# Score tiles computed in pairs, with the row-maximum term as four 32-row matmuls fed from a second copy of the staged maxima

A Trainium2 kernel in raw Bass, reviewed for correctness before it was run.

## The reference

~~~python
import numpy as np
import jax
import jax.numpy as jnp
def _softmax(x, axis=-1):
    return jax.nn.softmax(x, axis=axis)
def _gelu(x):
    return jax.nn.gelu(x, approximate=True)
def _silu(x):
    return jax.nn.silu(x)
def _sigmoid(x):
    return jax.nn.sigmoid(x)
def _layernorm(x, axis=-1, eps=1e-05):
    m = jnp.mean(x, axis=axis, keepdims=True)
    v = jnp.var(x, axis=axis, keepdims=True)
    return (x - m) / jnp.sqrt(v + eps)
def _scatter_add(tgt, idx, src, axis=0):
    return tgt.at[idx].add(src)
def _segment_sum(src, seg, n):
    return jax.ops.segment_sum(src, seg, n)
kernel_name = 'mk_conv_seq_d2_conv_nchw128_r2_a7c1d2'
def setup_inputs(seed: int=0):
    np.random.seed(seed)
    _w = jnp.asarray
    def _rec_inputs():
        import jax
        import jax.numpy as jnp
        _gk = jax.random.key(seed)
        x = -0.0005207 + 1.001 * jax.random.normal(jax.random.fold_in(_gk, 1), (4, 64, 32, 32), jnp.float32)
        return x
    x = _rec_inputs()
    def _L0_conv_setup():
        import jax, jax.numpy as jnp
        import numpy as np
        EPS = 1e-05
        GROUPS = 32
        def group_norm(x, w, b):
            B, C, H, W = x.shape
            g = x.reshape(B, GROUPS, C // GROUPS, H, W)
            mean = g.mean(axis=(2, 3, 4), keepdims=True)
            var = g.var(axis=(2, 3, 4), keepdims=True)
            g = (g - mean) * jax.lax.rsqrt(var + EPS)
            g = g.reshape(B, C, H, W)
            return g * w[None, :, None, None] + b[None, :, None, None]
        key = jax.random.key(seed)
        ks = jax.random.split(key, 8)
        B, C, H, W = (4, 64, 32, 32)
        s = 1.0 / np.sqrt(C)
        return {'x': jax.random.normal(ks[0], (B, C, H, W), jnp.float32), 'norm_w': jax.random.normal(ks[1], (C,), jnp.float32), 'norm_b': jax.random.normal(ks[2], (C,), jnp.float32), 'Wq': jax.random.normal(ks[3], (C, C), jnp.float32) * s, 'bq': jnp.zeros((C,), jnp.float32), 'Wk': jax.random.normal(ks[4], (C, C), jnp.float32) * s, 'bk': jnp.zeros((C,), jnp.float32), 'Wv': jax.random.normal(ks[5], (C, C), jnp.float32) * s, 'bv': jnp.zeros((C,), jnp.float32), 'Wo': jax.random.normal(ks[6], (C, C), jnp.float32) * s, 'bo': jnp.zeros((C,), jnp.float32)}
    _L0_conv_all = _L0_conv_setup()
    _L0_conv_in = {k: v for k, v in _L0_conv_all.items() if k in ('norm_w', 'norm_b', 'Wq', 'bq', 'Wk', 'bk', 'Wv', 'bv', 'Wo', 'bo')}
    del _L0_conv_all
    def _L1_conv_setup():
        import jax, jax.numpy as jnp
        import numpy as np
        C = 64
        NUM_GROUPS = 32
        EPS = 1e-06
        def group_norm(x, gamma, beta):
            N, Cc, H, W = x.shape
            xg = x.reshape(N, NUM_GROUPS, -1)
            mean = xg.mean(axis=-1, keepdims=True)
            var = ((xg - mean) ** 2).mean(axis=-1, keepdims=True)
            xn = ((xg - mean) * jax.lax.rsqrt(var + EPS)).reshape(N, Cc, H, W)
            return xn * gamma[None, :, None, None] + beta[None, :, None, None]
        def conv1x1(x, w, b):
            return jnp.einsum('nchw,oc->nohw', x, w) + b[None, :, None, None]
        key = jax.random.key(seed)
        ks = jax.random.split(key, 11)
        s = 1.0 / np.sqrt(C)
        return {'x': jax.random.normal(ks[0], (4, C, 32, 32), dtype=jnp.float32), 'gamma': jnp.ones((C,), jnp.float32), 'beta': jnp.zeros((C,), jnp.float32), 'wq': jax.random.normal(ks[1], (C, C), jnp.float32) * s, 'bq': jnp.zeros((C,), jnp.float32), 'wk': jax.random.normal(ks[2], (C, C), jnp.float32) * s, 'bk': jnp.zeros((C,), jnp.float32), 'wv': jax.random.normal(ks[3], (C, C), jnp.float32) * s, 'bv': jnp.zeros((C,), jnp.float32), 'wo': jax.random.normal(ks[4], (C, C), jnp.float32) * s, 'bo': jnp.zeros((C,), jnp.float32)}
    _L1_conv_all = _L1_conv_setup()
    _L1_conv_in = {k: v for k, v in _L1_conv_all.items() if k in ('gamma', 'beta', 'wq', 'bq', 'wk', 'bk', 'wv', 'bv', 'wo', 'bo')}
    del _L1_conv_all
    return {'x': x, 'L0_conv_norm_w': _L0_conv_in['norm_w'], 'L0_conv_norm_b': _L0_conv_in['norm_b'], 'L0_conv_Wq': _L0_conv_in['Wq'], 'L0_conv_bq': _L0_conv_in['bq'], 'L0_conv_Wk': _L0_conv_in['Wk'], 'L0_conv_bk': _L0_conv_in['bk'], 'L0_conv_Wv': _L0_conv_in['Wv'], 'L0_conv_bv': _L0_conv_in['bv'], 'L0_conv_Wo': _L0_conv_in['Wo'], 'L0_conv_bo': _L0_conv_in['bo'], 'L1_conv_gamma': _L1_conv_in['gamma'], 'L1_conv_beta': _L1_conv_in['beta'], 'L1_conv_wq': _L1_conv_in['wq'], 'L1_conv_bq': _L1_conv_in['bq'], 'L1_conv_wk': _L1_conv_in['wk'], 'L1_conv_bk': _L1_conv_in['bk'], 'L1_conv_wv': _L1_conv_in['wv'], 'L1_conv_bv': _L1_conv_in['bv'], 'L1_conv_wo': _L1_conv_in['wo'], 'L1_conv_bo': _L1_conv_in['bo']}
def reference(x, L0_conv_norm_w, L0_conv_norm_b, L0_conv_Wq, L0_conv_bq, L0_conv_Wk, L0_conv_bk, L0_conv_Wv, L0_conv_bv, L0_conv_Wo, L0_conv_bo, L1_conv_gamma, L1_conv_beta, L1_conv_wq, L1_conv_bq, L1_conv_wk, L1_conv_bk, L1_conv_wv, L1_conv_bv, L1_conv_wo, L1_conv_bo):
    import jax
    import jax.numpy as jnp
    def _L0_conv_ref(x, norm_w, norm_b, Wq, bq, Wk, bk, Wv, bv, Wo, bo):
        import jax, jax.numpy as jnp
        import numpy as np
        EPS = 1e-05
        GROUPS = 32
        def group_norm(x, w, b):
            B, C, H, W = x.shape
            g = x.reshape(B, GROUPS, C // GROUPS, H, W)
            mean = g.mean(axis=(2, 3, 4), keepdims=True)
            var = g.var(axis=(2, 3, 4), keepdims=True)
            g = (g - mean) * jax.lax.rsqrt(var + EPS)
            g = g.reshape(B, C, H, W)
            return g * w[None, :, None, None] + b[None, :, None, None]
        B, C, H, W = x.shape
        h = group_norm(x, norm_w, norm_b)
        h = h.transpose(0, 2, 3, 1)
        q = jnp.einsum('bhwc,cd->bhwd', h, Wq) + bq
        k = jnp.einsum('bhwc,cd->bhwd', h, Wk) + bk
        v = jnp.einsum('bhwc,cd->bhwd', h, Wv) + bv
        N = H * W
        qf = q.reshape(B, N, C)
        kf = k.reshape(B, N, C)
        vf = v.reshape(B, N, C)
        scores = jnp.einsum('bnc,bmc->bnm', qf, kf) * C ** (-0.5)
        attn = jax.nn.softmax(scores, axis=-1)
        o = jnp.einsum('bnm,bmc->bnc', attn, vf)
        o = jnp.einsum('bnc,cd->bnd', o, Wo) + bo
        o = o.reshape(B, H, W, C).transpose(0, 3, 1, 2)
        return x + o
    def _L1_conv_ref(x, gamma, beta, wq, bq, wk, bk, wv, bv, wo, bo):
        import jax, jax.numpy as jnp
        import numpy as np
        C = 64
        NUM_GROUPS = 32
        EPS = 1e-06
        def group_norm(x, gamma, beta):
            N, Cc, H, W = x.shape
            xg = x.reshape(N, NUM_GROUPS, -1)
            mean = xg.mean(axis=-1, keepdims=True)
            var = ((xg - mean) ** 2).mean(axis=-1, keepdims=True)
            xn = ((xg - mean) * jax.lax.rsqrt(var + EPS)).reshape(N, Cc, H, W)
            return xn * gamma[None, :, None, None] + beta[None, :, None, None]
        def conv1x1(x, w, b):
            return jnp.einsum('nchw,oc->nohw', x, w) + b[None, :, None, None]
        N, Cc, H, W = x.shape
        L = H * W
        xn = group_norm(x, gamma, beta)
        q = conv1x1(xn, wq, bq).reshape(N, Cc, L)
        k = conv1x1(xn, wk, bk).reshape(N, Cc, L)
        v = conv1x1(xn, wv, bv).reshape(N, Cc, L)
        scale = 1.0 / jnp.sqrt(jnp.asarray(Cc, x.dtype))
        scores = jnp.einsum('ncl,ncm->nlm', q, k) * scale
        weights = jax.nn.softmax(scores, axis=-1)
        attn = jnp.einsum('nlm,ncm->ncl', weights, v).reshape(N, Cc, H, W)
        return x + conv1x1(attn, wo, bo)
    def _gn(v, G=32, eps=1e-05):
        B_, C_, H_, W_ = v.shape
        g = v.reshape(B_, G, C_ // G, H_, W_)
        m = jnp.mean(g, axis=(2, 3, 4), keepdims=True)
        s = jnp.var(g, axis=(2, 3, 4), keepdims=True)
        return ((g - m) / jnp.sqrt(s + eps)).reshape(v.shape)
    def _ln_c(v, eps=1e-06):
        m = jnp.mean(v, axis=1, keepdims=True)
        s = jnp.var(v, axis=1, keepdims=True)
        return (v - m) / jnp.sqrt(s + eps)
    def _ln_t(v, eps=1e-05):
        m = jnp.mean(v, axis=-1, keepdims=True)
        s = jnp.var(v, axis=-1, keepdims=True)
        return (v - m) / jnp.sqrt(s + eps)
    def _to_tokens(v):
        B_, C_, H_, W_ = v.shape
        return v.reshape(B_, C_, H_ * W_).transpose(0, 2, 1)
    def _from_tokens(t, like):
        B_, C_, H_, W_ = like.shape
        return t.transpose(0, 2, 1).reshape(B_, C_, H_, W_)
    x = _L0_conv_ref(x, L0_conv_norm_w, L0_conv_norm_b, L0_conv_Wq, L0_conv_bq, L0_conv_Wk, L0_conv_bk, L0_conv_Wv, L0_conv_bv, L0_conv_Wo, L0_conv_bo)
    x = _L1_conv_ref(x, L1_conv_gamma, L1_conv_beta, L1_conv_wq, L1_conv_bq, L1_conv_wk, L1_conv_bk, L1_conv_wv, L1_conv_bv, L1_conv_wo, L1_conv_bo)
    return x
_drawn_inputs = setup_inputs
def setup_inputs(seed=0):
    import zlib
    import numpy as np
    out = dict(_drawn_inputs(seed))
    spreads = {'L0_conv_bq': (0.0, 0.389),
     'L0_conv_bk': (0.0, 0.8),
     'L0_conv_bv': (0.0, 0.1),
     'L0_conv_bo': (0.0, 0.1),
     'L1_conv_gamma': (1.0, 0.2),
     'L1_conv_beta': (0.0, 0.1),
     'L1_conv_bq': (0.0, 0.8),
     'L1_conv_bk': (0.0, 0.8),
     'L1_conv_bv': (0.0, 0.1),
     'L1_conv_bo': (0.0, 0.1)}
    factors = {}
    for name, (base, spread) in spreads.items():
        noise = np.random.default_rng([zlib.crc32(name.encode()), seed]).standard_normal(out[name].shape)
        drawn = base * np.exp(spread * noise) if base else spread * noise
        out[name] = jnp.asarray(drawn.astype(out[name].dtype))
    for name, factor in factors.items():
        out[name] = (out[name] * factor).astype(out[name].dtype)
    return out
~~~

## The kernel before

This version passed the check below.

~~~python
from contextlib import ExitStack
import concourse.bass as bass
from concourse import mybir
ALU = mybir.AluOpType
ACT = mybir.ActivationFunctionType
AX = mybir.AxisListType
F32 = mybir.dt.float32
F32R = mybir.dt.float32r
P = 128
C = P // 2
WA = WB = 0
WQ, WK = WA, WA + C
NORM_W, NORM_B, BIAS_QK = P, P + 1, P + 2
VAL_T = P + 3
OUT_W = VAL_T + P
BIAS_O, BIAS_V = OUT_W + P, OUT_W + P + 1
LAYER_COLS = OUT_W + P + 2
EPS = (1e-5, 1e-6)
LAYERS = 2
RING = 3
LEAD = 2
EARLY = 3
CHUNKS = 4
def attention_pair(nc, x, layer_params, consts, out):
    B, _, HALF = x.shape
    N = 2 * HALF
    TILES = N // P
    UNITS = LAYERS * B
    ADDS = TILES - 1
    SCALE = float(C) ** -0.5
    JS = HALF // P
    GN = 7
    STATS = 6
    QUAD = P // 4
    IN_PLACE = list(range(32))
    PAIRED = [lane ^ 1 for lane in IN_PLACE]
    with ExitStack() as ctx:
        def sb(name, shape, dt=F32):
            return ctx.enter_context(nc.sbuf_tensor(name, shape, dt))
        def psum(name, shape):
            return ctx.enter_context(nc.psum_tensor(name, shape, F32))
        def sem(name):
            return ctx.enter_context(nc.semaphore(name))
        xs = sb("xs", [P, (LAYERS + 1) * B * HALF])
        layer = [sb(f"layer{n}", [P, LAYER_COLS]) for n in range(LAYERS)]
        wvo = [sb(f"wvo{n}", [P, P]) for n in range(LAYERS)]
        out_const = [sb(f"out_const{n}", [P, 1]) for n in range(LAYERS)]
        bias_q = [sb(f"bias_q{n}", [P, 1]) for n in range(LAYERS)]
        bias_k = [sb(f"bias_k{n}", [P, 1]) for n in range(LAYERS)]
        ident = sb("ident", [P, P])
        ones = sb("ones", [P, C])
        ones_r = sb("ones_r", [P, P], F32R)
        minus_half = sb("minus_half", [P, 1])
        spread = [sb(f"spread{n}", [P, P]) for n in range(2)]
        stats = sb("stats", [P, 4 * STATS])
        group = sb("group", [P, 2])
        neg_mean = sb("neg_mean", [P, 1])
        var_eps = sb("var_eps", [P, 1])
        rstd = sb("rstd", [P, 1])
        gain = sb("gain", [P, 1])
        shift = sb("shift", [P, 1])
        h = sb("h", [P, HALF])
        q_hi = [sb(f"q_hi{b}", [P, HALF], F32R) for b in range(RING)]
        q_lo = [sb(f"q_lo{b}", [P, HALF], F32R) for b in range(RING)]
        keys = [sb(f"keys{b}", [P, 2 * N], F32R) for b in range(RING)]
        q_row = [sb(f"q_row{b}", [P, HALF], F32R) for b in range(2)]
        vals = [sb(f"vals{b}", [P, HALF]) for b in range(RING)]
        neg_part = [sb(f"neg_part{b}", [P, 2 * TILES]) for b in range(2)]
        neg_max = [sb(f"neg_max{b}", [P, TILES]) for b in range(2)]
        max_rows = sb("max_rows", [TILES, P], F32R)
        probs = [sb(f"probs{t}", [P, N]) for t in range(TILES)]
        prob_sum = [sb(f"prob_sum{b}", [P, N]) for b in range(2)]
        attn = [sb(f"attn{b}", [P, HALF]) for b in range(2)]
        rden = sb("rden", [P, HALF])
        last_rden = sb("last_rden", [P, HALF // 2])
        ps_scores = [psum(f"ps_scores{b}", [P, N]) for b in range(2)]
        ps_max = psum("ps_max", [P, N])
        ps_attn = psum("ps_attn", [P, HALF])
        ps_misc = psum("ps_misc", [P, HALF])
        x_in = [sem(f"x_in{b}") for b in range(B)]
        params_in = [sem(f"params_in{n}") for n in range(LAYERS)]
        consts_in = sem("consts_in")
        ones_set = sem("ones_set")
        half_set = sem("half_set")
        spread_set = sem("spread_set")
        spread_mm = sem("spread_mm")
        spread_copied = sem("spread_copied")
        ones_r_set = sem("ones_r_set")
        wvo_zero = sem("wvo_zero")
        rows_zero = sem("rows_zero")
        biases_set = sem("biases_set")
        setup_mm = sem("setup_mm")
        setup_done = sem("setup_done")
        gn_step = sem("gn_step")
        var_ready = sem("var_ready")
        rstd_ready = sem("rstd_ready")
        h_ready = sem("h_ready")
        proj_mm = sem("proj_mm")
        q_hi_done = sem("q_hi_done")
        k_hi_done = sem("k_hi_done")
        q_lo_done = sem("q_lo_done")
        k_lo_done = sem("k_lo_done")
        v_mm = sem("v_mm")
        v_copied = sem("v_copied")
        x_biased = sem("x_biased")
        full_done = sem("full_done")
        k_hi_swapped = [sem(f"k_hi_swapped{b}") for b in range(RING)]
        k_lo_swapped = [sem(f"k_lo_swapped{b}") for b in range(RING)]
        max_mm = sem("max_mm")
        max_done = sem("max_done")
        max_ready = sem("max_ready")
        max_turned = sem("max_turned")
        max_staged = sem("max_staged")
        row_in = [sem(f"row_in{b}") for b in range(2)]
        scores_mm = sem("scores_mm")
        exp_done = sem("exp_done")
        pv_mm = sem("pv_mm")
        added = sem("added")
        late_added = sem("late_added")
        den_mm = sem("den_mm")
        attn_copied = sem("attn_copied")
        rden_done = sem("rden_done")
        normed = sem("normed")
        final_done = sem("final_done")
        last_normed = sem("last_normed")
        last_final = sem("last_final")
        stored = sem("stored")
        full_q, full_k = attn
        LAST = UNITS - 1
        LATE = prob_sum[(LAST + 1) % 2]
        def slot(unit):
            return slice(unit * HALF, (unit + 1) * HALF)
        def chunk(c):
            return slice(c * HALF // CHUNKS, (c + 1) * HALF // CHUNKS)
        def last_half(part):
            at = (LAST + B) * HALF + part * HALF // 2
            return slice(at, at + HALF // 2)
        def halves():
            return (slice(0, HALF), slice(HALF, N))
        def last_swap(unit):
            return 32 * (unit // RING + 1)
        def last_row(unit):
            return 16 * (unit // 2 + 1)
        block = ctx.enter_context(nc.Block())
        @block.sync
        def _(sp):
            for b in range(B):
                sp.dma_start(xs[:, slot(b)], x[b]).then_inc(x_in[b], 16)
            def swap_k_hi(u):
                t = keys[u % RING]
                sp.wait_ge(k_hi_done, u + 1)
                sp.dma_start(t[0:C, N:N + HALF].bitcast(F32), t[C:P, 0:HALF].bitcast(F32)).then_inc(k_hi_swapped[u % RING], 16)
                sp.dma_start(t[C:P, N:N + HALF].bitcast(F32), t[0:C, 0:HALF].bitcast(F32)).then_inc(k_hi_swapped[u % RING], 16)
            def swap_k_lo(u):
                t = keys[u % RING]
                sp.wait_ge(k_lo_done, u + 1)
                sp.dma_start(t[0:C, N + HALF:2 * N].bitcast(F32), t[C:P, HALF:N].bitcast(F32)).then_inc(k_lo_swapped[u % RING], 16)
                sp.dma_start(t[C:P, N + HALF:2 * N].bitcast(F32), t[0:C, HALF:N].bitcast(F32)).then_inc(k_lo_swapped[u % RING], 16)
            def place_rows(u):
                sp.wait_ge(max_staged, u + 1)
                if u < 2:
                    sp.wait_ge(rows_zero, u + 1)
                rows = q_row[u % 2][0:P:C, :].bitcast(F32).rearrange("p (t n) -> p t n", t=JS)
                sp.dma_start(rows, max_rows[:, :].bitcast(F32)).then_inc(row_in[u % 2], 16)
            def store(image):
                unit = UNITS - B + image
                sp.wait_ge(final_done, unit + 1)
                sp.dma_start(out[image], xs[:, slot(unit + B)]).then_inc(stored, 16)
            swap_k_hi(0)
            swap_k_lo(0)
            swap_k_hi(1)
            place_rows(0)
            swap_k_lo(1)
            for w in range(UNITS):
                if w + 2 < UNITS:
                    swap_k_hi(w + 2)
                    swap_k_lo(w + 2)
                if w + 1 < UNITS:
                    place_rows(w + 1)
                if w > B:
                    store(w - 1 - B)
            sp.wait_ge(last_final, 1)
            sp.dma_start(out[B - 1, :, 0:HALF // 2], xs[:, last_half(0)]).then_inc(stored, 16)
            sp.wait_ge(stored, 16 * (B + 1))
        @block.gpsimd
        def _(pool):
            pool.memset(ones[:, :], 1.0).then_inc(ones_set, 1)
            pool.memset(minus_half[:, :], -0.5).then_inc(half_set, 1)
            for n in range(LAYERS):
                pool.memset(wvo[n][:, :], 0.0).then_inc(wvo_zero, 1)
            pool.memset(ones_r[:, :].bitcast(F32), 1.0).then_inc(ones_r_set, 1)
            def root(u):
                pool.wait_ge(var_ready, u + 1)
                pool.tensor_tensor(rstd[:, :], var_eps[:, :], minus_half[:, :], ALU.pow).then_inc(rstd_ready, 1)
            def add(u, t):
                pool.wait_ge(exp_done, TILES * u + t + 1)
                if t == 1:
                    if u >= 2:
                        pool.wait_ge(den_mm, u - 1)
                    first = probs[0]
                else:
                    pool.wait_ge(added, ADDS * u + t - 1)
                    first = prob_sum[u % 2]
                pool.tensor_tensor(prob_sum[u % 2][:, :], first[:, :], probs[t][:, :], ALU.add).then_inc(added, 1)
            def finish(u):
                pool.wait_ge(rden_done, CHUNKS * (u + 1))
                pool.wait_ge(attn_copied, u + 1)
                a = attn[u % 2]
                pool.tensor_tensor(a[:, :], a[:, :], rden[:, :], ALU.mult).then_inc(normed, 1)
                pool.wait_ge(normed, u + 1)
                pool.wait_ge(x_biased, u + 1)
                pool.tensor_tensor(xs[:, slot(u + B)], a[:, :], xs[:, slot(u)], ALU.add).then_inc(final_done, 1)
            def lows(u):
                pool.wait_ge(q_hi_done, u + 1)
                pool.wait_ge(full_done, 2 * u + 1)
                pool.tensor_tensor(q_lo[u][:, :], full_q[:, :], q_hi[u][:, :].bitcast(F32),
                                   ALU.subtract).then_inc(q_lo_done, 1)
                pool.wait_ge(k_hi_done, u + 1)
                pool.wait_ge(full_done, 2 * u + 2)
                pool.tensor_tensor(keys[u][:, HALF:N], full_k[:, :], keys[u][:, 0:HALF].bitcast(F32),
                                   ALU.subtract).then_inc(k_lo_done, 1)
            pool.wait_ge(half_set, 1)
            root(0)
            for b in range(2):
                pool.memset(q_row[b][:, :].bitcast(F32), 0.0).then_inc(rows_zero, 1)
            root(1)
            lows(0)
            lows(1)
            root(2)
            for w in range(UNITS):
                for t in range(1, TILES if w < LAST else EARLY):
                    if t == 4 and 0 < w < LAST - 1:
                        finish(w - 1)
                    if t == TILES - 1 and w + 3 < UNITS:
                        root(w + 3)
                    add(w, t)
        @block.scalar
        def _(act):
            for n in range(LAYERS):
                act.dma_start(layer[n][:, :], layer_params[n]).then_inc(params_in[n], 16)
            act.dma_start(ident[:, :], consts[:, 0:P]).then_inc(consts_in, 16)
            def spread_biases(n):
                act.wait_ge(params_in[n], 16)
                for rows in (slice(0, C), slice(C, P)):
                    act.activation(bias_q[n][rows, :], layer[n][0:C, BIAS_QK:BIAS_QK + 1], ACT.Copy)
                    mm = act.activation(bias_k[n][rows, :], layer[n][C:P, BIAS_QK:BIAS_QK + 1], ACT.Copy)
                mm.then_inc(biases_set, 1)
            def apply_norm(u):
                act.wait_ge(gn_step, GN * u + 7)
                if u:
                    act.wait_ge(v_mm, u)
                act.activation(h[:, :], xs[:, slot(u)], ACT.Identity, bias=shift[:, :],
                               scale=gain[:, :]).then_inc(h_ready, 1)
            def high_q(u):
                act.wait_ge(biases_set, u // B + 1)
                act.wait_ge(proj_mm, u + 1)
                act.activation(q_hi[u % RING][:, 0:HALF], ps_scores[0][:, 0:HALF], ACT.Identity,
                               bias=bias_q[u // B][:, :]).then_inc(q_hi_done, 1)
            def high_k(u):
                act.activation(keys[u % RING][:, 0:HALF], ps_scores[0][:, HALF:N], ACT.Identity,
                               bias=bias_k[u // B][:, :]).then_inc(k_hi_done, 1)
            def copy_v(u):
                act.wait_ge(v_mm, u + 1)
                v = vals[u % RING][:, :]
                if u < 2:
                    act.activation(v.rearrange("p (n j c) -> p j n c", n=2, j=JS),
                                   ps_misc[:, :].rearrange("p (j n c) -> p j n c", j=JS, n=2), ACT.Copy).then_inc(v_copied, 1)
                else:
                    act.activation(v.rearrange("p (n m) -> p n m", n=2),
                                   ps_scores[1][:, :].rearrange("p (n m) -> p n m", n=2)[:, :, 0:JS * C],
                                   ACT.Copy).then_inc(v_copied, 1)
            def bias_x(u):
                act.wait_ge(setup_done, u // B + 1)
                act.wait_ge(h_ready, u + 1)
                act.activation(xs[:, slot(u)], xs[:, slot(u)], ACT.Identity,
                               bias=out_const[u // B][:, :]).then_inc(x_biased, 1)
            def stage_max(u):
                if u:
                    act.wait_ge(row_in[(u - 1) % 2], last_row(u - 1))
                act.wait_ge(max_turned, u + 1)
                act.activation(max_rows[:, :], ps_misc[0:TILES, 0:P], ACT.Copy).then_inc(max_staged, 1)
            def exp(u, t):
                act.wait_ge(scores_mm, TILES * u + t + 1)
                if u:
                    act.wait_ge(pv_mm, TILES * (u - 1) + t + 1)
                    act.wait_ge(added, ADDS * (u - 1) + max(t, 1))
                act.activation(probs[t][:, :], ps_scores[t % 2][:, :], ACT.Exp, scale=SCALE).then_inc(exp_done, 1)
            def set_spread():
                act.wait_ge(ones_set, 1)
                for n in range(2):
                    for half in range(2):
                        row = half * C + n * QUAD
                        act.activation(spread[n][:, half * C:(half + 1) * C], ones[:, :], ACT.Copy,
                                       scale=ident[:, row:row + 1]).then_inc(spread_set, 1)
            def copy_spread():
                act.wait_ge(spread_mm, 1)
                act.wait_ge(normed, LAST - 1)
                act.activation(attn[LAST % 2][:, :], ps_max[:, 0:HALF], ACT.Copy).then_inc(spread_copied, 1)
            def copy_attn(u):
                act.wait_ge(pv_mm, TILES * (u + 1))
                if u >= 2:
                    act.wait_ge(normed, u - 1)
                else:
                    act.wait_ge(k_lo_done, 2)
                act.activation(attn[u % 2][:, :], ps_attn[:, :], ACT.Copy).then_inc(attn_copied, 1)
            def full(u):
                act.wait_ge(q_hi_done, u + 1)
                if u:
                    act.wait_ge(q_lo_done, u)
                act.activation(full_q[:, :], ps_scores[0][:, 0:HALF], ACT.Identity,
                               bias=bias_q[u // B][:, :]).then_inc(full_done, 1)
                if u:
                    act.wait_ge(k_lo_done, u)
                act.activation(full_k[:, :], ps_scores[0][:, HALF:N], ACT.Identity,
                               bias=bias_k[u // B][:, :]).then_inc(full_done, 1)
            def setup(n):
                act.wait_ge(setup_mm, n + 1)
                act.wait_ge(wvo_zero, n + 1)
                for half in range(2):
                    rows = slice(half * C, half * C + C)
                    act.activation(wvo[n][rows, half * C:half * C + C], ps_attn[rows, 0:C], ACT.Copy)
                act.activation(out_const[n][:, :], ps_attn[:, C:C + 1], ACT.Identity,
                               bias=layer[n][:, BIAS_O:BIAS_O + 1]).then_inc(setup_done, 1)
            def affine(u):
                p = layer[u // B]
                act.wait_ge(rstd_ready, u + 1)
                act.activation(gain[:, :], rstd[:, :], ACT.Copy,
                               scale=p[:, NORM_W:NORM_W + 1]).then_inc(gn_step, 1)
                act.wait_ge(gn_step, GN * u + 6)
                act.activation(shift[:, :], neg_mean[:, :], ACT.Identity, scale=gain[:, :],
                               bias=p[:, NORM_B:NORM_B + 1]).then_inc(gn_step, 1)
            spread_biases(0)
            setup(0)
            apply_norm(0)
            act.wait_ge(proj_mm, 1)
            high_k(0)
            full(0)
            affine(1)
            apply_norm(1)
            copy_v(0)
            high_q(1)
            high_k(1)
            full(1)
            copy_v(1)
            bias_x(0)
            bias_x(1)
            spread_biases(1)
            stage_max(0)
            setup(1)
            for w in range(UNITS):
                prep = w + 2 < UNITS
                exp(w, 0)
                exp(w, 1)
                if w:
                    copy_attn(w - 1)
                if prep:
                    apply_norm(w + 2)
                exp(w, 2)
                exp(w, 3)
                if prep:
                    high_q(w + 2)
                    high_k(w + 2)
                    copy_v(w + 2)
                exp(w, 4)
                exp(w, 5)
                if prep:
                    bias_x(w + 2)
                if w + 1 < UNITS:
                    stage_max(w + 1)
                else:
                    set_spread()
                exp(w, 6)
                exp(w, 7)
            copy_spread()
            act.wait_ge(last_final, 2)
            act.dma_start(out[B - 1, :, HALF // 2:HALF], xs[:, last_half(1)]).then_inc(stored, 16)
        @block.vector
        def _(dve):
            def gn_group(u):
                base = GN * u
                if u:
                    dve.wait_ge(gn_step, base)
                    dve.wait_ge(rstd_ready, u)
                dve.bn_stats(stats[:, 0:STATS], xs[:, slot(u)]).then_inc(gn_step, 1)
                dve.wait_ge(gn_step, base + 1)
                dve.stream_shuffle(stats[:, STATS:2 * STATS], stats[:, 0:STATS], PAIRED).then_inc(gn_step, 1)
                dve.wait_ge(gn_step, base + 2)
                dve.stream_shuffle(stats[0:C, 2 * STATS:4 * STATS], stats[C:P, 0:2 * STATS], IN_PLACE)
                dve.stream_shuffle(stats[C:P, 2 * STATS:4 * STATS], stats[0:C, 0:2 * STATS], IN_PLACE).then_inc(gn_step, 1)
                dve.wait_ge(gn_step, base + 3)
                dve.bn_aggr(group[:, :], stats[:, :]).then_inc(gn_step, 1)
                dve.wait_ge(gn_step, base + 4)
                dve.tensor_scalar(var_eps[:, :], group[:, 1:2], EPS[u // B], None, ALU.add).then_inc(var_ready, 1)
                dve.tensor_scalar(neg_mean[:, :], group[:, 0:1], -1.0, None, ALU.mult).then_inc(gn_step, 1)
            def gn_affine(u):
                base = GN * u
                p = layer[u // B]
                dve.wait_ge(rstd_ready, u + 1)
                if u:
                    dve.wait_ge(h_ready, u)
                dve.tensor_scalar(gain[:, :], rstd[:, :], p[:, NORM_W:NORM_W + 1], None, ALU.mult).then_inc(gn_step, 1)
                dve.wait_ge(gn_step, base + 6)
                dve.tensor_scalar(shift[:, :], neg_mean[:, :], gain[:, :], p[:, NORM_B:NORM_B + 1],
                                  ALU.mult, ALU.add).then_inc(gn_step, 1)
            def low_q(u):
                dve.wait_ge(q_hi_done, u + 1)
                dve.scalar_tensor_tensor(out=q_lo[u % RING][:, :], in0=ps_scores[0][:, 0:HALF],
                                         scalar=bias_q[u // B][:, :],
                                         in1=q_hi[u % RING][:, 0:HALF].bitcast(F32),
                                         op0=ALU.add, op1=ALU.subtract).then_inc(q_lo_done, 1)
            def low_k(u):
                dve.wait_ge(k_hi_done, u + 1)
                dve.scalar_tensor_tensor(out=keys[u % RING][:, HALF:N], in0=ps_scores[0][:, HALF:N],
                                         scalar=bias_k[u // B][:, :],
                                         in1=keys[u % RING][:, 0:HALF].bitcast(F32),
                                         op0=ALU.add, op1=ALU.subtract).then_inc(k_lo_done, 1)
            def row_max(u, t, ps=ps_max):
                block_, j = divmod(t, JS)
                at = block_ * TILES + j
                dve.wait_ge(max_mm, TILES * u + t + 1)
                dve.tensor_reduce(neg_part[u % 2][:, at:at + JS + 1:JS],
                                  ps[:, :].rearrange("p (h n) -> p h n", h=2), AX.X, ALU.max,
                                  negate=True).then_inc(max_done, 1)
                if t == TILES - 1:
                    dve.wait_ge(max_done, TILES * (u + 1))
                    if u >= 2:
                        dve.wait_ge(max_turned, u - 1)
                    dve.tensor_reduce(neg_max[u % 2][:, :],
                                      neg_part[u % 2][:, :].rearrange("p (b t) -> p t b", b=2), AX.X,
                                      ALU.min).then_inc(max_ready, 1)
            def reciprocal(u, c):
                if c == 0:
                    dve.wait_ge(den_mm, u + 1)
                    if u:
                        dve.wait_ge(normed, u)
                dve.reciprocal(rden[:, chunk(c)], ps_misc[:, chunk(c)]).then_inc(rden_done, 1)
            def finish(u):
                a = attn[u % 2]
                dve.wait_ge(attn_copied, u + 1)
                dve.wait_ge(rden_done, CHUNKS * (u + 1))
                dve.tensor_tensor(a[:, :], a[:, :], rden[:, :], ALU.mult).then_inc(normed, 1)
                dve.wait_ge(normed, u + 1)
                dve.wait_ge(x_biased, u + 1)
                dve.tensor_tensor(xs[:, slot(u + B)], a[:, :], xs[:, slot(u)], ALU.add).then_inc(final_done, 1)
            def add_late(t):
                dve.wait_ge(exp_done, TILES * LAST + t + 1)
                if t == EARLY:
                    dve.wait_ge(den_mm, LAST)
                    dve.wait_ge(added, ADDS * LAST + EARLY - 1)
                    first = prob_sum[LAST % 2]
                else:
                    dve.wait_ge(late_added, t - EARLY)
                    first = LATE
                dve.tensor_tensor(LATE[:, :], first[:, :], probs[t][:, :], ALU.add).then_inc(late_added, 1)
            dve.wait_ge(x_in[0], 16)
            gn_group(0)
            dve.wait_ge(params_in[0], 16)
            gn_affine(0)
            dve.wait_ge(x_in[1], 16)
            gn_group(1)
            dve.wait_ge(biases_set, 1)
            dve.wait_ge(proj_mm, 1)
            dve.tensor_scalar(q_hi[0][:, :], ps_scores[0][:, 0:HALF], bias_q[0][:, :], None,
                              ALU.add).then_inc(q_hi_done, 1)
            for t in range(TILES):
                row_max(0, t, (ps_max, ps_scores[1])[t % 2])
            row_max(1, 0, ps_max)
            row_max(1, 1, ps_scores[1])
            dve.wait_ge(x_in[2], 16)
            gn_group(2)
            for b in range(3, B):
                dve.wait_ge(x_in[b], 16)
            for w in range(UNITS):
                prep = w + 2 < UNITS
                nxt = w + 1 < UNITS
                if nxt:
                    row_max(w + 1, 2)
                if prep and not w:
                    gn_affine(w + 2)
                if nxt:
                    row_max(w + 1, 3)
                if prep and w:
                    gn_affine(w + 2)
                if nxt:
                    row_max(w + 1, 4)
                if nxt:
                    row_max(w + 1, 5)
                if w:
                    reciprocal(w - 1, 0)
                    reciprocal(w - 1, 1)
                if prep:
                    low_q(w + 2)
                    low_k(w + 2)
                elif nxt:
                    row_max(w + 1, 6)
                if w:
                    reciprocal(w - 1, 2)
                    reciprocal(w - 1, 3)
                if prep:
                    row_max(w + 1, 6)
                if nxt:
                    row_max(w + 1, 7)
                if w == LAST - 1:
                    finish(w - 1)
                if prep:
                    row_max(w + 2, 0)
                    row_max(w + 2, 1)
                if w + 3 < UNITS:
                    if w + 3 >= B:
                        dve.wait_ge(final_done, w + 3 - B + 1)
                    gn_group(w + 3)
                if w == LAST:
                    for t in range(EARLY, TILES - 1):
                        add_late(t)
            dve.wait_ge(den_mm, UNITS)
            dve.wait_ge(rden_done, CHUNKS * LAST)
            for c in range(2):
                cols = chunk(c)
                dve.reciprocal(last_rden[:, cols], ps_misc[:, cols]).then_inc(rden_done, 1)
            finish(LAST - 1)
            dve.wait_ge(normed, LAST)
            dve.wait_ge(spread_copied, 1)
            dve.wait_ge(pv_mm, TILES * UNITS)
            dve.wait_ge(x_biased, UNITS)
            for part in range(2):
                cols = slice(part * HALF // 2, (part + 1) * HALF // 2)
                dve.tensor_tensor(rden[:, cols], ps_attn[:, cols], attn[LAST % 2][:, cols], ALU.mult).then_inc(last_normed, 1)
                dve.wait_ge(last_normed, part + 1)
                dve.tensor_tensor(xs[:, last_half(part)], rden[:, cols],
                                  xs[:, LAST * HALF + cols.start:LAST * HALF + cols.stop],
                                  ALU.add).then_inc(last_final, 1)
        @block.tensor
        def _(pe):
            def keep_warm(times, ps=ps_scores[1]):
                for _ in range(times):
                    pe.matmul(ps[0:C, 0:C], ones[:, :], ones[:, :], start=True, stop=True)
            def project(u):
                p = layer[u // B]
                pe.wait_ge(h_ready, u + 1)
                first, second = slice(0, C), slice(C, P)
                q, k = ps_scores[0][:, 0:HALF], ps_scores[0][:, HALF:N]
                pe.matmul(q[first, :], p[first, WQ:WQ + C], h[first, :], start=True, stop=True)
                pe.matmul(q[second, :], p[second, WQ:WQ + C], h[second, :], start=True, stop=True)
                pe.matmul(k[second, :], p[first, WK:WK + C], h[first, :], start=True, stop=True)
                pe.matmul(k[first, :], p[second, WK:WK + C], h[second, :], start=True, stop=True).then_inc(proj_mm, 1)
            def project_v(u):
                ps, v = ps_scores[1], wvo[u // B]
                for j in range(JS):
                    cols, at = slice(j * P, (j + 1) * P), j * C
                    if u < 2:
                        mm = pe.matmul(ps_misc[:, cols], h[:, cols], v[:, :], start=True, stop=True)
                    else:
                        pe.matmul(ps[:, at:at + C], h[0:C, cols], v[0:C, 0:C], start=True, stop=True)
                        mm = pe.matmul(ps[:, HALF + at:HALF + at + C], h[C:P, cols], v[C:P, C:P], start=True, stop=True)
                mm.then_inc(v_mm, 1)
            def max_scores(u, t, ps=ps_max):
                block_, j = divmod(t, JS)
                q, k = q_hi[u % RING], keys[u % RING]
                if t == 0:
                    pe.wait_ge(q_hi_done, u + 1)
                    pe.wait_ge(k_hi_done, u + 1)
                elif t == JS:
                    pe.wait_ge(k_hi_swapped[u % RING], last_swap(u))
                mine, cols = slice(j * P, (j + 1) * P), slice(block_ * N, block_ * N + HALF)
                pe.matmul(ps[:, 0:HALF], q[0:C, mine], k[0:C, cols], start=True, stop=True)
                pe.matmul(ps[:, HALF:N], q[C:P, mine], k[C:P, cols], start=True, stop=True).then_inc(max_mm, 1)
            def turn_max(u):
                pe.wait_ge(max_ready, u + 1)
                pe.transpose(ps_misc[0:TILES, 0:P], neg_max[u % 2][:, :], ident[:, :]).then_inc(max_turned, 1)
            def scores(u, t):
                q, ql, k, row = q_hi[u % RING], q_lo[u % RING], keys[u % RING], q_row[u % 2]
                if t == 0:
                    pe.wait_ge(k_lo_swapped[u % RING], last_swap(u))
                    pe.wait_ge(q_lo_done, u + 1)
                g = TILES * u + t
                if g >= 2:
                    pe.wait_ge(exp_done, g - 1)
                ps = ps_scores[t % 2]
                n, j = divmod(t, JS)
                a, b = (1 - n) * N + j * P, n * N + j * P
                top, low = slice(0, C), slice(C, P)
                left, right = ps[:, 0:HALF], ps[:, HALF:N]
                pe.matmul(left, k[top, a:a + P], q[top, 0:HALF], start=True, stop=False)
                pe.matmul(right, k[low, b:b + P], q[low, 0:HALF], start=True, stop=False)
                pe.matmul(left, k[top, a:a + P], ql[top, :], start=False, stop=False)
                pe.matmul(right, k[low, b:b + P], ql[low, :], start=False, stop=False)
                pe.matmul(left, k[top, a + HALF:a + HALF + P], q[top, 0:HALF], start=False, stop=False)
                pe.matmul(right, k[low, b + HALF:b + HALF + P], q[low, 0:HALF], start=False, stop=False)
                if t == 0:
                    pe.wait_ge(row_in[u % 2], last_row(u))
                pe.matmul(left, ones_r[top, :], row[top, :], start=False, stop=True)
                pe.matmul(right, ones_r[low, :], row[low, :], start=False, stop=True).then_inc(scores_mm, 1)
            def values(u, t):
                if t == 0:
                    pe.wait_ge(v_copied, u + 1)
                    if u:
                        pe.wait_ge(attn_copied, u)
                pe.wait_ge(exp_done, TILES * u + t + 1)
                n, j = divmod(t, JS)
                v = vals[u % RING][:, n * JS * C + j * C:n * JS * C + (j + 1) * C]
                for half, cols in enumerate(halves()):
                    mm = pe.matmul(ps_attn[half * C:(half + 1) * C, :], v, probs[t][:, cols],
                                   start=(t == 0), stop=(t == TILES - 1))
                mm.then_inc(pv_mm, 1)
            def denominators(u):
                pe.wait_ge(added, ADDS * (u + 1))
                for half, cols in enumerate(halves()):
                    mm = pe.matmul(ps_misc[half * C:(half + 1) * C, :], ones[:, :], prob_sum[u % 2][:, cols],
                                   start=True, stop=True)
                mm.then_inc(den_mm, 1)
            def denominators_last(part):
                if part == 0:
                    pe.wait_ge(rden_done, CHUNKS * LAST)
                    pe.wait_ge(exp_done, TILES * UNITS)
                else:
                    pe.wait_ge(late_added, TILES - 1 - EARLY)
                summed = (probs[TILES - 1], LATE)[part]
                for q in range(4):
                    cols = slice(q * HALF // 2, (q + 1) * HALF // 2)
                    mm = pe.matmul(ps_misc[q * QUAD:(q + 1) * QUAD, 0:HALF // 2], ones[:, 0:QUAD], summed[:, cols],
                                   start=(part == 0), stop=(part == 1))
                if part == 1:
                    mm.then_inc(den_mm, 1)
            def spread_reciprocals():
                pe.wait_ge(spread_set, 4)
                pe.wait_ge(rden_done, CHUNKS * LAST + 2)
                for n in range(2):
                    mm = pe.matmul(ps_max[:, n * HALF // 2:(n + 1) * HALF // 2], spread[n][:, :], last_rden[:, :],
                                   start=True, stop=True)
                mm.then_inc(spread_mm, 1)
            def setup(n):
                p = layer[n]
                pe.wait_ge(params_in[n], 16)
                if n:
                    pe.wait_ge(setup_done, n)
                pe.matmul(ps_attn[:, 0:C], p[0:C, VAL_T:VAL_T + P], p[0:C, OUT_W:OUT_W + C], start=True, stop=True)
                pe.matmul(ps_attn[:, C:C + 1], p[0:C, OUT_W:OUT_W + P], p[0:C, BIAS_V:BIAS_V + 1],
                          start=True, stop=True).then_inc(setup_mm, 1)
            pe.wait_ge(ones_set, 1)
            keep_warm(20)
            setup(0)
            keep_warm(12)
            project(0)
            keep_warm(5)
            max_scores(0, 0, ps_max)
            max_scores(0, 1, ps_scores[1])
            pe.wait_ge(setup_done, 1)
            project_v(0)
            pe.wait_ge(max_done, 1)
            max_scores(0, 2, ps_max)
            keep_warm(4, ps_attn)
            pe.wait_ge(full_done, 2)
            project(1)
            pe.wait_ge(max_done, 2)
            max_scores(0, 3, ps_scores[1])
            pe.wait_ge(max_done, 3)
            max_scores(0, 4, ps_max)
            pe.wait_ge(v_copied, 1)
            project_v(1)
            for t in range(5, TILES):
                pe.wait_ge(max_done, t - 1)
                max_scores(0, t, (ps_max, ps_scores[1])[t % 2])
                keep_warm(6, ps_attn)
            pe.wait_ge(max_done, TILES - 1)
            max_scores(1, 0, ps_max)
            pe.wait_ge(v_copied, 2)
            setup(1)
            pe.wait_ge(consts_in, 16)
            turn_max(0)
            pe.wait_ge(max_done, TILES)
            max_scores(1, 1, ps_scores[1])
            pe.wait_ge(setup_done, 2)
            keep_warm(12, ps_attn)
            pe.wait_ge(ones_r_set, 1)
            pe.wait_ge(full_done, 4)
            for w in range(UNITS):
                prep = w + 2 < UNITS
                nxt = w + 1 < UNITS
                def next_max(m):
                    if m < TILES and nxt:
                        pe.wait_ge(max_done, TILES * (w + 1) + m)
                        max_scores(w + 1, m)
                    elif m >= TILES and prep:
                        pe.wait_ge(max_done, TILES * (w + 2) + m - TILES)
                        max_scores(w + 2, m - TILES)
                if w:
                    next_max(2)
                scores(w, 0)
                if w == 0:
                    next_max(2)
                scores(w, 1)
                next_max(3)
                if w:
                    values(w - 1, 6)
                    values(w - 1, 7)
                next_max(4)
                scores(w, 2)
                scores(w, 3)
                next_max(5)
                if w:
                    pe.wait_ge(max_staged, w + 1)
                    denominators(w - 1)
                if prep:
                    pe.wait_ge(exp_done, TILES * w + 3)
                    project(w + 2)
                    pe.wait_ge(exp_done, TILES * w + 4)
                    project_v(w + 2)
                values(w, 0)
                values(w, 1)
                next_max(6)
                if prep:
                    pe.wait_ge(q_lo_done, w + 3)
                    pe.wait_ge(k_lo_done, w + 3)
                scores(w, 4)
                if prep:
                    pe.wait_ge(v_copied, w + 3)
                scores(w, 5)
                next_max(7)
                values(w, 2)
                values(w, 3)
                if nxt:
                    if w:
                        pe.wait_ge(rden_done, CHUNKS * w)
                    else:
                        pe.wait_ge(max_staged, 1)
                    turn_max(w + 1)
                next_max(8)
                scores(w, 6)
                scores(w, 7)
                next_max(9)
                if w < LAST:
                    values(w, 4)
                    values(w, 5)
            values(LAST, 4)
            denominators_last(0)
            denominators_last(1)
            values(LAST, 5)
            values(LAST, 6)
            spread_reciprocals()
            values(LAST, 7)
def pack_layer(np, wq, wk, bq, bk, v_rows, o_cols, bv, bo, norm_w, norm_b):
    C = wq.shape[0]
    p = np.zeros((P, LAYER_COLS), wq.dtype)
    for half, at in enumerate((WA, WB)):
        rows = slice(half * C, half * C + C)
        p[rows, at:at + C] = wq
        p[rows, at + C:at + P] = wk
        p[rows, NORM_W] = norm_w
        p[rows, NORM_B] = norm_b
        p[rows, BIAS_QK] = (bq, bk)[half]
        p[rows, BIAS_O] = bo
        p[0:C, VAL_T + half * C:VAL_T + half * C + C] = v_rows
        p[0:C, OUT_W + half * C:OUT_W + half * C + C] = o_cols
    p[0:C, BIAS_V] = bv
    return p
def kernel(**inputs):
    import numpy as np
    import concourse.bacc as bacc
    from concourse.bass_utils import run_bass_kernel_spmd
    a = {k: np.asarray(v) for k, v in inputs.items()}
    x = a["x"]
    B, C, H, W = x.shape
    half = H * W // 2
    xh = np.ascontiguousarray(x.reshape(B, C, 2, half).transpose(0, 2, 1, 3).reshape(B, 2 * C, half))
    g0 = lambda n: a["L0_conv_" + n]
    g1 = lambda n: a["L1_conv_" + n]
    layers = np.stack([
        pack_layer(np, g0("Wq"), g0("Wk"), g0("bq"), g0("bk"), g0("Wv").T, g0("Wo"), g0("bv"), g0("bo"),
                   g0("norm_w"), g0("norm_b")),
        pack_layer(np, g1("wq").T, g1("wk").T, g1("bq"), g1("bk"), g1("wv"), g1("wo").T, g1("bv"), g1("bo"),
                   g1("gamma"), g1("beta")),
    ])
    per_group = C // 32
    group = np.arange(P) % C // per_group
    consts = np.concatenate([np.eye(P), (group[:, None] == group[None, :]) / (4 * per_group)], 1).astype(np.float32)
    nc = bacc.Bacc("TRN2", target_bir_lowering=False, num_devices=1)
    arrays = {"x_dram": xh, "layers_dram": layers, "consts_dram": consts}
    aps = [nc.dram_tensor(k, v.shape, F32, kind="ExternalInput").ap() for k, v in arrays.items()]
    out = nc.dram_tensor("out_dram", xh.shape, F32, kind="ExternalOutput").ap()
    attention_pair(nc, *aps, out)
    r = run_bass_kernel_spmd(nc, [arrays], core_ids=[0])
    got = r.results[0]["out_dram"]
    return got.reshape(B, 2, C, half).transpose(0, 2, 1, 3).reshape(B, C, H, W)
~~~

## The change

The change merges each even score tile with the odd tile after it, so that the four matmuls adding the negated row maxima stand together and each use a different 32-row strip of the PE array. Even tiles take the maxima as their last accumulation step, and odd tiles take them as their first. The staged maxima are therefore placed twice in `q_row`, at partitions 0/64 and 32/96. The aim is to let the four short-contraction matmuls overlap instead of running as two pairs of 64-row matmuls.

~~~diff
--- before.py
+++ after.py
@@ -139,9 +139,9 @@
             return (slice(0, HALF), slice(HALF, N))
         def last_swap(unit):
             return 32 * (unit // RING + 1)
         def last_row(unit):
-            return 16 * (unit // 2 + 1)
+            return 32 * (unit // 2 + 1)
         block = ctx.enter_context(nc.Block())
         @block.sync
         def _(sp):
             for b in range(B):
@@ -159,10 +159,11 @@
             def place_rows(u):
                 sp.wait_ge(max_staged, u + 1)
                 if u < 2:
                     sp.wait_ge(rows_zero, u + 1)
-                rows = q_row[u % 2][0:P:C, :].bitcast(F32).rearrange("p (t n) -> p t n", t=JS)
-                sp.dma_start(rows, max_rows[:, :].bitcast(F32)).then_inc(row_in[u % 2], 16)
+                for first in (0, QUAD):
+                    rows = q_row[u % 2][first:P:C, :].bitcast(F32).rearrange("p (t n) -> p t n", t=JS)
+                    sp.dma_start(rows, max_rows[:, :].bitcast(F32)).then_inc(row_in[u % 2], 16)
             def store(image):
                 unit = UNITS - B + image
                 sp.wait_ge(final_done, unit + 1)
                 sp.dma_start(out[image], xs[:, slot(unit + B)]).then_inc(stored, 16)
@@ -566,31 +567,42 @@
                 pe.matmul(ps[:, HALF:N], q[C:P, mine], k[C:P, cols], start=True, stop=True).then_inc(max_mm, 1)
             def turn_max(u):
                 pe.wait_ge(max_ready, u + 1)
                 pe.transpose(ps_misc[0:TILES, 0:P], neg_max[u % 2][:, :], ident[:, :]).then_inc(max_turned, 1)
-            def scores(u, t):
-                q, ql, k, row = q_hi[u % RING], q_lo[u % RING], keys[u % RING], q_row[u % 2]
+            def products(u, t):
+                q, ql, k = q_hi[u % RING], q_lo[u % RING], keys[u % RING]
                 if t == 0:
                     pe.wait_ge(k_lo_swapped[u % RING], last_swap(u))
                     pe.wait_ge(q_lo_done, u + 1)
-                g = TILES * u + t
-                if g >= 2:
-                    pe.wait_ge(exp_done, g - 1)
                 ps = ps_scores[t % 2]
                 n, j = divmod(t, JS)
                 a, b = (1 - n) * N + j * P, n * N + j * P
                 top, low = slice(0, C), slice(C, P)
                 left, right = ps[:, 0:HALF], ps[:, HALF:N]
-                pe.matmul(left, k[top, a:a + P], q[top, 0:HALF], start=True, stop=False)
-                pe.matmul(right, k[low, b:b + P], q[low, 0:HALF], start=True, stop=False)
+                opens, closes = t % 2 == 0, t % 2 == 1
+                pe.matmul(left, k[top, a:a + P], q[top, 0:HALF], start=opens, stop=False)
+                pe.matmul(right, k[low, b:b + P], q[low, 0:HALF], start=opens, stop=False)
                 pe.matmul(left, k[top, a:a + P], ql[top, :], start=False, stop=False)
                 pe.matmul(right, k[low, b:b + P], ql[low, :], start=False, stop=False)
-                pe.matmul(left, k[top, a + HALF:a + HALF + P], q[top, 0:HALF], start=False, stop=False)
-                pe.matmul(right, k[low, b + HALF:b + HALF + P], q[low, 0:HALF], start=False, stop=False)
+                pe.matmul(left, k[top, a + HALF:a + HALF + P], q[top, 0:HALF], start=False, stop=closes)
+                return pe.matmul(right, k[low, b + HALF:b + HALF + P], q[low, 0:HALF], start=False, stop=closes)
+            def scores(u, t):
+                g = TILES * u + t
+                row = q_row[u % 2]
+                if g > 1:
+                    pe.wait_ge(exp_done, g - 1)
+                products(u, t)
                 if t == 0:
                     pe.wait_ge(row_in[u % 2], last_row(u))
-                pe.matmul(left, ones_r[top, :], row[top, :], start=False, stop=True)
-                pe.matmul(right, ones_r[low, :], row[low, :], start=False, stop=True).then_inc(scores_mm, 1)
+                if g:
+                    pe.wait_ge(exp_done, g)
+                for place, ps in enumerate(ps_scores):
+                    for half, cols in enumerate(halves()):
+                        rows = slice(half * C + place * QUAD, half * C + (place + 1) * QUAD)
+                        mm = pe.matmul(ps[:, cols], ones_r[rows, :], row[rows, :], start=(place == 1), stop=(place == 0))
+                    if place == 0:
+                        mm.then_inc(scores_mm, 1)
+                products(u, t + 1).then_inc(scores_mm, 1)
             def values(u, t):
                 if t == 0:
                     pe.wait_ge(v_copied, u + 1)
                     if u:
@@ -687,16 +699,14 @@
                     next_max(2)
                 scores(w, 0)
                 if w == 0:
                     next_max(2)
-                scores(w, 1)
                 next_max(3)
                 if w:
                     values(w - 1, 6)
                     values(w - 1, 7)
                 next_max(4)
                 scores(w, 2)
-                scores(w, 3)
                 next_max(5)
                 if w:
                     pe.wait_ge(max_staged, w + 1)
                     denominators(w - 1)
@@ -710,12 +720,10 @@
                 next_max(6)
                 if prep:
                     pe.wait_ge(q_lo_done, w + 3)
                     pe.wait_ge(k_lo_done, w + 3)
+                    pe.wait_ge(v_copied, w + 3)
                 scores(w, 4)
-                if prep:
-                    pe.wait_ge(v_copied, w + 3)
-                scores(w, 5)
                 next_max(7)
                 values(w, 2)
                 values(w, 3)
                 if nxt:
@@ -725,9 +733,8 @@
                         pe.wait_ge(max_staged, 1)
                     turn_max(w + 1)
                 next_max(8)
                 scores(w, 6)
-                scores(w, 7)
                 next_max(9)
                 if w < LAST:
                     values(w, 4)
                     values(w, 5)
~~~

## The check

The check is the build for the chip, then a run in the instruction-level simulator with its race detector on. The run must end, and the outputs must be finite and agree with the reference within bounds. The ways it can end:

A. it passes
B. a data race: two accesses to the same memory (SBUF, PSUM or DRAM) that nothing orders, a PSUM bank conflict among them
C. a semaphore race: a wait that different increments can meet, or an increment or clear that is not ordered with a wait and can change what the wait sees
D. deadlock or hang: instructions wait on each other for ever, whether the build finds the cycle, the simulator stops, or the run times out
E. NaN or inf turns up in an output or on the way
F. wrong values: finite, but they differ from the reference by more than the check allows
G. a read of memory that was never written or still holds another tile's data, or an access out of bounds
H. the build refuses the kernel: no space, an operand or instruction that the hardware rules do not allow, or a check of the builder such as low-precision accumulation
I. the chip stops the program with an error

## The review, before the run

**Row placement.** `q_row[u % 2][first:P:C, :]` with `first` 0 and 32 gives partitions {0, 64} and {32, 96}, each `[2, 4, 128]` against `max_rows` `[8, 128]`. Each 32-row strip in `scores` (0–31, 64–95, 32–63, 96–127) holds exactly one filled row. The rest are zero from the Pool memset, which `rows_zero` orders before the DMA. Safe.

**`row_in` counts.** Two DMAs of 16 per unit give 32 per use of a buffer, and `last_row` is `32 * (unit // 2 + 1)`. Both the PE wait and the wait in `stage_max` ask for the full count, so `max_rows` is not overwritten while either DMA reads it. `q_row` reuse stays ordered through `turn_max(u)`, which follows all of `scores(u-2, …)` on PE. Safe.

**Accumulation flags.** Even tile: products open with `start=opens`, and the row matmul closes. Odd tile: the row matmul has `start=(place == 1)`, and products continue with `start=False` and close. Each half is 512 fp32, one bank, so the four row matmuls write four different banks. The PSUM page of the Trainium skill warns of different row tiles writing one bank at once. Here consecutive writers of one bank share row strips, so they serialise.

**`scores_mm`.** There are two increments per call and four calls per unit, so 8. The first follows the even tile's right half and the second the odd tile's last product, matching `TILES * u + t + 1` in `exp`.

**Steady-state bank reuse.** `exp_done >= g-1` frees `ps_scores[0]`, and `exp_done >= g` frees `ps_scores[1]` before the place-1 matmuls. `project_v(w+2)` uses `ps_scores[1]`, and `v_copied` is now awaited before `scores(w, 4)`. The `q_lo_done` and `k_lo_done` waits cover `ps_scores[0]`. Safe.

**Deadlock.** `scores(w, 0)` waits for `exp(w-1, 7)`, which needs only PE work from iteration w-1. `copy_v(w+2)` precedes `exp(w, 4)` and needs nothing from `scores(w, 4)`. `turn_max(w+1)` still precedes `scores(w, 6)`. No cycle found.

**First trip, `ps_scores[1]`: the least trusted place.** For g = 0 both `if g > 1` and `if g` are false, so neither `exp_done` wait exists. The previous user of `ps_scores[1]` is the prologue: PE issues `max_scores(1, 1, ps_scores[1])`, and DVE reads it in `row_max(1, 1, ps_scores[1])`, which brings `max_done` to 10.

In the earlier version `scores(0, 0)` touched only `ps_scores[0]`. Then `if w == 0: next_max(2)` waited for `max_done >= TILES * 1 + 2 = 10`, and only then did `scores(0, 1)` write `ps_scores[1]`. Now `scores(w, 0)` itself writes `ps_scores[1]` (place 1 and `products(u, t + 1)`), while `next_max(2)` still comes after it. The last `max_done` wait ahead of that write is `pe.wait_ge(max_done, TILES)`, only 8.

Other waits PE passes between `max_scores(1, 1)` and the place-1 matmul:
- `setup_done >= 2`: ACT `setup(1)`, which depends on PE and Pool.
- `ones_r_set`: Pool.
- `full_done >= 4`: ACT, earlier.
- `k_lo_swapped[0]`, `q_lo_done >= 1`: Pool `lows(0)` and SP.
- `row_in[0] >= 32`: SP, from `max_staged`, from `max_turned`, from `max_ready >= 1`. That last increment is made at the end of `row_max(0, 7)`, before `row_max(1, 0)` and `row_max(1, 1)` in DVE order.

None follows `row_max(1, 1)`. The DVE read of both `ps_scores[1]` banks and the PE `start=True` write are unordered. The row DMA may make the write late enough in time, but no semaphore guarantees it. A happens-before detector should report a write-after-read race on `ps_scores[1]`. For w ≥ 1 the max tiles use `ps_max`, so only the first trip is exposed.

**Build.** f32r operands starting at partitions 32 and 96 are new here. The TensorE page allows row tiles at 0/32/64/96, so a refusal is unlikely.

**Numerics.** Adding the maximum first changes only fp32 summation order. Harmless.

Chances: A 8%, B 81%, C 2%, D 2%, E 1%, F 1%, G 1%, H 3%, I 1%.

Forecast: B

## The result

The version failed with a data race.

~~~text
PsumBankConflict: PSUM bank conflict (core 0): PE WRITE(ps_scores1) and the earlier DVE READ(ps_scores1) both use PSUM bank 2, partitions 0-31, and nothing orders them: the earlier instruction is DVE instruction #28 and engine PE is only synchronized with DVE instructions through #26. Two engines may not access one 2048-byte PSUM bank within the same 32-partition quadrant at the same time, reads included and whether or not their bytes overlap (here partitions 0-127 on DVE and 0-127 on PE): the bank is one single-ported RAM per partition and the hardware does not arbitrate. On trn2 the NEFF runs to completion and NRT reports TRAINIUM_NC_ERROR_TYPE_PSUM_COLLISION (NRT_EXEC_COMPLETED_WITH_ERR, code 1004), a colliding read can return corrupted data and a colliding Activation or DVE write is mostly dropped; measured for every pairing of a PE write, an Activation read or write and a DVE read or write in one block, clean across quadrants and across banks. Order the two with a semaphore wait, or put them on different banks. (neuron-cc's scheduler fences such pairs, in a pass concourse does not run; Tile serializes the accesses to each PSUM bank.)
Prior Instruction I-839 : DVE TensorReduce wait:S[max_mm]>=10 out=[dt.float32@neg_part1_set+1:[[16, 128], [4, 2]]] in=[dt.float32@ps_scores1_set:[[1024, 128], [512, 2], [1, 512]]] op=AluOpType.max axis=AxisListType.X negate=True  update:S[max_done]++1
Current Instruction I-1339 :  PE Matmult out=[dt.float32@ps_scores1_set:[[1024, 128], [1, 512]]] in=[dt.float32r@q_row0_set+16384:[[512, 32], [1, 512]], dt.float32r@ones_r_set+4096:[[128, 32], [1, 128]]] start_tensor_calc=True stop_tensor_calc=False tile_size=(32, 128) tile_position=(32, 0) 
~~~

## The repair

A later version passed the same check. Against the failing version:

~~~diff
--- before.py
+++ after.py
@@ -695,11 +695,8 @@
                     elif m >= TILES and prep:
                         pe.wait_ge(max_done, TILES * (w + 2) + m - TILES)
                         max_scores(w + 2, m - TILES)
-                if w:
-                    next_max(2)
+                next_max(2)
                 scores(w, 0)
-                if w == 0:
-                    next_max(2)
                 next_max(3)
                 if w:
                     values(w - 1, 6)
~~~

## Why

The message names both parties, and the code places them. The earlier instruction is a DVE `TensorReduce` that waits for `S[max_mm]>=10`, writes `neg_part1` and reads `ps_scores1`. In `row_max` the wait is `TILES * u + t + 1`, and 10 means u = 1, t = 1. So it is `row_max(1, 1, ps_scores[1])`, issued before the DVE main loop.

The current instruction is a PE matmul that writes the left half of `ps_scores1`. It reads `q_row0` and `ones_r` from partition 32 and has `start_tensor_calc=True`. That is the first place-1 matmul of the new loop in `scores`, `start=(place == 1)` with `rows` beginning at `QUAD`. Every later call of `scores` comes after the wait of `next_max(2)` for `max_done` to reach 10, so it belongs to `scores(0, 0)`.

The DVE numbers can be counted out, leaving waits aside:
- `gn_group(0)` issues 7 instructions (1–7) and `gn_affine(0)` 2 (8–9).
- `gn_group(1)` issues 7 (10–16), and the `q_hi[0]` instruction is 17.
- The eight tiles of `row_max(0, t)` are 18–25, and the closing reduce that raises `max_ready` is 26.
- `row_max(1, 0)` is 27 and `row_max(1, 1)` is 28.

This gives exactly the message's "#28" and "through #26". PE learns of 26 from `pe.wait_ge(max_ready, u + 1)` in `turn_max(0)`. The `row_in` chain also reaches back only to that same increment.

Nothing later on PE reaches 28 before that write. After `turn_max(0)`, `pe.wait_ge(max_done, TILES)` asks for 8, while `row_max(1, 1)` makes the tenth `max_done`. The waits on `setup_done`, `ones_r_set`, `full_done`, `k_lo_swapped`, `q_lo_done` and `row_in` do not follow it either. Inside `scores`, `if g > 1` and `if g` both skip their waits for g = 0.

The version before the change was ordered by the place of one wait. Its `scores(0, 0)` wrote only `ps_scores[0]`. The lines `if w == 0:` / `next_max(2)` then waited for `max_done` at `TILES * (w + 1) + m` = 10, and only after that did `scores(w, 1)` write `ps_scores[1]`. The change folded tile 1 into `scores(w, 0)`, so the loop's first write of `ps_scores[1]` moved ahead of that wait, which stayed where it was.

The repair drops the `if w:` and the later `if w == 0:` call and runs `next_max(2)` before `scores(w, 0)` on every trip. For w = 0, PE now waits for `max_done >= 10` before any matmul of `scores(0, 0)`, which places instruction 28 before the write. This is a real ordering, so it cures the fault and does not merely silence the check.

It adds no cycle. Besides the DVE work ahead of it, `row_max(1, 1)` needs only `max_scores(1, 1, ps_scores[1])`, which stands earlier on PE, and the repaired version passed. For w ≥ 1 the order is what it already was. Every changed line of the repair belongs to this one move.

The check stopped at bank 2. The same DVE instruction also reads the right half of `ps_scores1`, so the right-half place-1 matmul has the same missing order, and the same wait covers it. The evidence does not settle whether the two accesses overlap in time, since PE waits for two row DMAs first.

## On a chip

It could do harm: the tool message and the PSUM page of the Trainium skill both say that a PE write and a DVE read on one bank and quadrant at the same time raise a collision error (status 1004) and can corrupt the read, here a row-maximum partial. No chip run shows whether the two meet in time: the wait for the row DMAs delays the PE write without ordering it.

## The review in hindsight

The review was right, in letter, buffer and trip. The step that decided it was to set g = 0 in the new guards, "both `if g > 1` and `if g` are false", and then look for the previous user of `ps_scores[1]` in the prologue. It compared the wait that PE had passed, 8, with the increment it needed, 10, and listed each remaining wait to show that none follows `row_max(1, 1)`. It also explained why the earlier version was safe. The tool's "#28" against "#26" agrees with its remark that the `row_in` chain ends at the `max_ready` increment of `row_max(0, 7)`.

One side step went further than its support. "Here consecutive writers of one bank share row strips, so they serialise" is an inference that the cited page does not state for matmuls of different row heights. It had no part in the result.

## What to carry to other kernels

When two steps are merged into one, list the waits that stood between them, because each may have been the only order for a buffer that the second step touches. Check the first trip by itself: a guard such as `if g:` drops the steady-state wait, and the buffer's previous user may then be in the prologue. Compare the count the waiter has passed with the count the last reader raises. A DMA that happens to delay the writer is not an order unless its chain of semaphores passes through that reader or something ordered after it.
